# A change to a kernel

A Trainium2 kernel in raw Bass. Each change is traced through the code before it is run; then its result is given, and at the end why.

## The inputs

From the reference program:

~~~python
kernel_name = 'mk_decoder_preln_d2_seqx_r8_7fb845'
~~~

The reference program's inputs, by name, type and shape:

~~~text
x: float32 [64, 64, 256]
ctx_2048: float32 [64, 64, 256]
L0_attn_mu_r: float32 [256]
L0_attn_mu_k: float32 [256]
L0_attn_mu_v: float32 [256]
L0_attn_wkv_w: float32 [256]
L0_attn_wkv_u: float32 [256]
L0_attn_Wr: float32 [256, 256]
L0_attn_Wk: float32 [256, 256]
L0_attn_Wv: float32 [256, 256]
L0_attn_Wo: float32 [256, 256]
L0_xattn_w_in: float32 [192, 64]
L0_xattn_b_in: float32 [192]
L0_xattn_w_out: float32 [64, 64]
L0_xattn_b_out: float32 [64]
L0_xattn_w_ct: float32 [64, 64]
L0_xattn_b_ct: float32 [64]
L0_ffn_w_gate_up: float32 [2048, 256]
L0_ffn_w_proj: float32 [256, 1024]
L1_attn_Wq: float32 [256, 256]
L1_attn_bq: float32 [256]
L1_attn_Wk: float32 [256, 256]
L1_attn_bk: float32 [256]
L1_attn_Wv: float32 [256, 256]
L1_attn_bv: float32 [256]
L1_attn_Wo: float32 [256, 256]
L1_attn_bo: float32 [256]
L1_ffn_Wr: float32 [256, 8]
L1_ffn_Wg: float32 [8, 256, 256]
L1_ffn_Wu: float32 [8, 256, 256]
L1_ffn_Wd: float32 [8, 256, 256]
~~~

## The kernel

This version passes the check below. Parts that the changes do not touch are left out, as marked.

~~~python
from contextlib import ExitStack
import numpy as np
import concourse.bass as bass
from concourse import mybir
F32 = mybir.dt.float32
BF16 = mybir.dt.bfloat16
ALU = mybir.AluOpType
ACT = mybir.ActivationFunctionType
AX = mybir.AxisListType
P = 128
SEQS, T, D = 64, 64, 256
PAIRS = SEQS * T // P
NT = D // P
S2 = P // T
HW = 8
HD = T // HW
NH = 16
DH = D // NH
BAND = 64
WIN = P + BAND
# ... lines 21 to 23 left out
PARTS_R = 2
# ... lines 25 to 32 left out
C_CAUSAL = C_BAND + 2 * WIN
# ... lines 34 to 43 left out
C_TOKEN = C_SPARE + BLOCKS
C_SELECT = C_TOKEN + 2 * (PAIRS // PARTS_R)
C_ALL = C_SELECT + 4 * P
def constant_table():
# ... lines 48 to 52 left out
    for mt in range(NT):
        i = mt * P + row[:, None]
        j = mt * BAND + np.arange(WIN)[None, :]
        c[:, C_BAND + mt * WIN:C_BAND + (mt + 1) * WIN] = np.where(abs(i - j) <= BAND, 0.0, -BIG)
# ... lines 57 to 64 left out
    for to in range(P):
        head, d = divmod(to, 8)
        g, b, a = head // 4, head // 2 % 2, head % 2
        c[32 * g + 16 * a + d, C_SELECT + b * P + to] = 1.0
        c[32 * g + 16 * a + 8 + d, C_SELECT + (2 + b) * P + to] = 1.0
# ... lines 70 to 78 left out
def nth(run, per, k):
    return run * per + k
def wait(eng, sem, value):
    if isinstance(value, int) and value <= 0:
        return
    eng.wait_ge(sem, value)
# ... lines 85 to 100 left out
        self.ps = ctx.enter_context(nc.psum_tensor("ps", [P, 8, 512], F32))
# ... lines 102 to 114 left out
def normalise(nc, v, core, out, p, width=1):
    last = None
    for w in range(width):
        last = nc.vector.tensor_scalar(out[:, w, :] if width > 1 else out,
# ... lines 119 to 123 left out
        self.core = core
# ... lines 125 to 139 left out
def begin_loads(core, name, loads):
    landed = core.nc.alloc_semaphore(name=name)
    with core.nc.Block() as block:
        @block.sync
        def _(sp):
            for to, of in loads:
                sp.dma_start(to, of).then_inc(landed, 16)
    return landed, 16 * len(loads)
def load_x(core, x_dram, const_dram, first, others, zeros, tiles):
    nc = core.nc
    parts, each = 4, PAIRS // 4
    with ExitStack() as ctx:
# ... lines 152 to 162 left out
        with nc.Block() as block:
            @block.sync
            def _(sp):
                sp.dma_start(core.c[:], const_dram).then_inc(consts, 16)
                for to, of in first:
                    sp.dma_start(to, of).then_inc(weights[0], 16)
# ... lines 169 to 178 left out
            def _(a):
# ... lines 180 to 182 left out
                for i in range(1, len(tiles), 2):
                    a.wait_ge(turned, i + 1)
                    to, of = copy_tile(i)
                    nc.scalar.activation(to, of, ACT.Copy).then_inc(copied[1], 1)
# ... lines 187 to 201 left out
            def _(g):
                g.wait_ge(cleared, len(zeros))
                for to, of in others:
                    g.dma_start(to, of).then_inc(weights[1], 16)
# ... lines 206 to 212 left out
def wide_attention(core, name, ctx_dram, w=None):
    nc, c, ps = core.nc, core.c, core.ps
    banded = w is not None
    NHS = S2 * HW
    width = WIN if banded else D
    RING = 2
    LEAD = 3
# ... lines 220 to 227 stand in the diff
    PARTS = 3
    R_MAX = 96
    MX = HW * NT
    with ExitStack() as ctx:
        def sb(n, shape, dt=F32):
# ... lines 233 to 243 left out
        qp = [[sb(f"qp{u}{s}", [P, HW, D], BF16) for s in range(S2)] for u in range(2)]
        kp = [[sb(f"kp{u}{s}", [P, HW, D], BF16) for s in range(S2)] for u in range(2)]
        mx = [sb(f"mx{s}", [P, MX]) for s in range(S2)]
# ... lines 247 to 249 left out
        ident16 = sb("ident16", [P, P], BF16)
        vs = [sb(f"vs{u}", [P, NHS, NT, COLS]) for u in range(2)]
        pr = [sb(f"pr{r}", [P, NT, D]) for r in range(2 * QUAD)]
        o_sb = sb("o", [P, 2, D])
        rden = sb("rden", [P, D])
        on = sb("on", [P, D])
        if banded:
            band16 = sb("band16", [P, NT, WIN], BF16)
            masked = sb("masked", [P, NT, WIN], BF16)
# ... lines 259 to 268 left out
        scores, maxed, max_parts, max_turned, max_kept = (sem(n) for n in ("scores", "maxed", "max_parts", "max_turned", "max_kept"))
        scores_t, exped, multiplied, o_kept, aligned, normal = (sem(n) for n in ("scores_t", "exped", "multiplied", "o_kept", "aligned", "normal"))
        gated_mm, gated, out_mm = (sem(n) for n in ("gated_mm", "gated", "out_mm"))
        def idx(p, j):
            return nth(p, NHS, j)
        def run(p, s):
# ... lines 275 to 280 stand in the diff
            @block.sync
            def _(sp):
                def load_context(p, u):
                    if banded:
                        wait(sp, gated, 2 * (p - 1))
                        to = enc[u][:]
# ... lines 287 to 290 left out
                def store(p, u):
# ... lines 292 to 295 left out
                    at = 0
                    for part, n in Q_ROWS:
                        src = parts[:, 0, part, :].rearrange("p (a d) -> p a d", a=1).broadcast_to([P, n, D])
                        sp.dma_start(scratch[u][0, :, at:at + n, :], src).then_inc(stored[u], 16)
                        at += n
                    at = 0
                    for n in K_ROWS:
                        sp.dma_start(scratch[u][1, :, at:at + n, :], parts[:, 1, 0:n, :]).then_inc(stored[u], 16)
                        at += n
                def place(p, u, s):
                    if s == 0:
                        sp.wait_ge(stored[u], by_parity(p, u, 96))
                    wait(sp, scores_t, idx(p - 2, HW * (s + 1)))
                    for m, to in enumerate((qp, kp)):
# ... lines 310 to 312 left out
                def place_maxima(p, u, s):
                    sp.wait_ge(max_kept, run(p, s) + 1)
                    rows = qp[u][s][R_MAX:R_MAX + PARTS, :, :].rearrange("r h (m n) -> r (h m) n", n=P)
# ... lines 316 to 340 left out
                    load_context(2, 0)
                place_maxima(0, 0, 0)
                over(sp, PAIRS, step)
            @block.tensor
            def _(pe):
                def make_scores(p, u, j):
# ... lines 347 to 357 stand in the diff
                    if h == 0:
                        pe.wait_ge(rows_in[u][s], by_parity(p, u, 16))
                    wait(pe, exped, idx(p, j) - RING + 1)
                    for nt in range(NT):
                        lo = nt * BAND if banded else 0
                        out = ps[:, BANK_T + j % RING, nt * D:nt * D + width]
                        mm = nc.tensor.matmul(out, kp[u][s][:, h, nt * P:(nt + 1) * P], qp[u][s][:, h, lo:lo + width],
                                              start=True, stop=not banded)
                        if banded:
                            mm = nc.tensor.matmul(out, ident16[:], band16[:, nt, :], start=False, stop=True)
                    mm.then_inc(scores_t, 1)
                def multiply(p, u, part):
                    t, nt = divmod(part, NT)
                    if nt == 0:
                        pe.wait_ge(exped, idx(p, QUAD * (t + 1)))
                    if part == 0:
                        pe.wait_ge(vo_ready, p + 1)
                        wait(pe, o_kept, p)
                    first = t % 2 == 0 and nt == 0
                    q = slice(0, D) if first or not banded else slice(nt * BAND, nt * BAND + WIN)
                    for g in range(QUAD):
                        out = ps[g * COLS:(g + 1) * COLS, BANK_O, t // 2 * D + q.start:t // 2 * D + q.stop]
# ... lines 380 to 394 stand in the diff
                    wait(pe, max_kept, run(p - 2, 0) + 1)
                    nc.tensor.matmul(ps[:, BANK_PREP, 0:D], w["q"], xn[u][:], start=True, stop=True)
                    nc.tensor.matmul(ps[:, BANK_PREP, D:2 * D], w["k"], xn[u][:], start=True, stop=True).then_inc(projected, 1)
                def make_values(p, u):
                    wait(pe, max_kept, run(p, 0))
                    if banded:
                        if p == 0:
                            pe.wait_ge(qk_ready, 2)
                        for nt in range(NT):
                            mm = nc.tensor.matmul(ps[:, BANK_PREP, nt * P:(nt + 1) * P], xn[u][:, nt * P:(nt + 1) * P], w["v"],
                                                  start=True, stop=True)
                    else:
                        pe.wait_ge(landed[u], by_parity(p, u))
                        wait(pe, vo_ready, p)
                        for nt in range(NT):
                            mm = nc.tensor.transpose(ps[:, BANK_PREP, nt * P:(nt + 1) * P], qk[u][:, 1, nt * P:(nt + 1) * P], core.ident)
                    mm.then_inc(v_made, 1)
                def turn_maxima(p, s):
# ... lines 413 to 418 left out
                    nc.tensor.transpose(ps[:, BANK_PREP, 0:P // 2].bitcast(BF16), mparts[:], ident16[:]).then_inc(max_turned, 1)
                def gate_product(p):
                    pe.wait_ge(normal, nth(p, 3, 3))
                    wait(pe, fin.made, nth(p - 1, 3, 1))
                    nc.tensor.matmul(ps[:, BANK_END, 0:D], w["out"], on[:], start=True, stop=True).then_inc(gated_mm, 1)
                def out_product(p):
                    pe.wait_ge(gated, nth(p, 2, 2))
                    nc.tensor.matmul(ps[:, BANK_END, 0:D], w["ct"], y[:], start=True, stop=True).then_inc(out_mm, 1)
                def step(p, u, first, last):
                    for j in range(NHS):
                        ahead = next_head(p, u, j + RING)
                        if there(ahead[0]):
                            make_scores_t(*ahead)
                        ahead = next_head(p + 1, 1 - u, j + LEAD)
                        if there(ahead[0]):
                            make_scores(*ahead)
                        if j % 2 == 1 and j > 1:
# ... lines 436 to 443 stand in the diff
                            make_values(p + 1, 1 - u)
                        if not last and j == 8:
# ... lines 446 to 452 stand in the diff
                if banded:
                    project(0, 0)
                    project(1, 1)
                make_values(0, 0)
                pe.wait_ge(preset, 1)
# ... lines 458 to 461 left out
                if banded:
                    project(2, 0)
                for j in range(LEAD):
                    make_scores(1, 1, j)
                for j in range(RING):
# ... lines 467 to 473 stand in the diff
            @block.vector
            def _(v):
                def maxima(p, j):
# ... lines 477 to 494 stand in the diff
                        wait(v, v_made, p - 1)
                        normalise(nc, v, core, xn[u][:], p).then_inc(normed, 1)
                    else:
# ... lines 498 to 504 stand in the diff
                def normal_o(p):
                    v.wait_ge(normal, nth(p, 3, 2))
                    if banded:
                        wait(v, gated_mm, p)
                    else:
                        wait(v, fin.made, nth(p - 1, 3, 1))
                    nc.vector.tensor_tensor(on[:], ps[:, BANK_N, 0:D], rden[:], ALU.mult).then_inc(normal, 1)
                def gate_by_context(p, u):
                    v.wait_ge(gated_mm, p + 1)
                    nc.vector.tensor_scalar(gate[:], ps[:, BANK_END, 0:D], w["b_out"], 0.0, ALU.add, ALU.max).then_inc(gated, 1)
# ... lines 515 to 517 left out
                def new_x(p, u):
                    if banded:
                        v.wait_ge(out_mm, p + 1)
                        nc.vector.scalar_tensor_tensor(out=core.x[:, p, :], in0=ps[:, BANK_END, 0:D], scalar=w["b_ct"],
                                                       in1=core.x[:, p, :], op0=ALU.add, op1=ALU.add).then_inc(fin.made, 1)
                    else:
                        v.wait_ge(normal, nth(p, 3, 3))
                        nc.vector.tensor_tensor(core.x[:, p, :], on[:], core.x[:, p, :], ALU.add).then_inc(fin.made, 1)
                    fin.statistics(nc, v, p)
                def values(p, u):
                    v.wait_ge(v_made, p + 1)
                    wait(v, multiplied, TURNS * (p - 1))
                    for nt in range(NT):
                        src = ps[:, BANK_PREP, nt * P:(nt + 1) * P].rearrange("p (g a d) -> p g a d", a=2, d=HD)
# ... lines 532 to 534 left out
                        if banded:
                            ins = nc.vector.tensor_tensor(out, src, w["b_v"].rearrange("p (g a d) -> p g a d", a=2, d=HD), ALU.add)
                        else:
                            ins = nc.vector.tensor_copy(out, src)
                    ins.then_inc(vo_ready, 1)
                def step(p, u, first, last):
                    for j in range(NHS):
                        ahead = next_head(p + 1, 1 - u, j + LEAD)
                        if there(ahead[0]):
                            maxima(ahead[0], ahead[2])
                        if j == 4 and not last:
# ... lines 546 to 556 stand in the diff
                        if j == 14 and not first and banded:
                            new_x(p - 1, 1 - u)
                normalise_q(0, 0)
                normalise_q(1, 1)
                nc.vector.memset(mparts[:], 0.0)
                nc.vector.tensor_copy(ident16[:], core.ident)
                if banded:
                    nc.vector.tensor_copy(band16[:].rearrange("p a b -> p (a b)"), c[:, C_BAND:C_BAND + NT * WIN])
                for u in range(2):
                    for s in range(S2):
                        ins = nc.vector.memset(qp[u][s][:].rearrange("p h d -> p (h d)"), 0.0)
                ins.then_inc(preset, 1)
                for u in range(2):
                    ins = nc.vector.memset(vs[u][:].rearrange("p a b c -> p (a b c)"), 0.0)
                ins.then_inc(preset, 1)
                v.wait_ge(preset, 2)
                for u in range(2):
                    for nt in range(NT):
                        base = vs[u][:, 0, nt, HD:2 * HD]
                        head = NT * COLS
                        ins = nc.vector.memset(bass.AP(base.tensor, base.offset, [list(base.ap[0]), [2 * head, NHS // 2], [head + 2 * HD, 2], [1, HD]]), 1.0)
                if banded:
                    for r in range(2 * QUAD):
                        for nt in range(NT):
                            lo = WIN if nt == 0 else 0
                            ins = nc.vector.memset(pr[r][:, nt, lo:lo + D - WIN], 0.0)
                ins.then_inc(preset, 1)
# ... lines 584 to 591 left out
                for half in range(2):
                    reciprocal_sums(PAIRS - 1, half)
# ... lines 594 to 598 left out
            def _(a):
                def exponentials(p, j):
                    a.wait_ge(scores_t, idx(p, j) + 1)
                    wait(a, multiplied, TURNS * p + 2 * (j // QUAD) - 2)
                    src = ps[:, BANK_T + j % RING, :].rearrange("p (a m) -> p a m", a=NT)[:, :, 0:width]
                    base = pr[j % (2 * QUAD)][:, 0, 0:width]
                    out = bass.AP(base.tensor, base.offset, [list(base.ap[0]), [D + (BAND if banded else 0), NT], [1, width]])
# ... lines 606 to 612 stand in the diff
                    wait(a, left_over, 2 * (p - 1))
                    nc.scalar.activation(qk[u][:, 0, :], ps[:, BANK_PREP, 0:D], ACT.Identity, bias=w["b_q"])
                    nc.scalar.activation(qk[u][:, 1, :], ps[:, BANK_PREP, D:2 * D], ACT.Identity, bias=w["b_k"]).then_inc(qk_ready, 1)
                def round_1(p, u):
                    if banded:
                        a.wait_ge(qk_ready, p + 1)
# ... lines 619 to 625 left out
                    a.wait_ge(left_over, 2 * p + 1)
                    nc.scalar.activation(parts[:, :, 1, :], rest[:], ACT.Copy).then_inc(rounded, 1)
                def keep_maxima(p, u, s):
                    a.wait_ge(max_turned, run(p, s) + 1)
                    if not (isinstance(p, int) and p < 1):
                        a.wait_ge(rows_in[1 - u][s], by_parity(p - 1, 1 - u, 16))
# ... lines 632 to 644 stand in the diff
                            if banded and j == 10:
                                projections(p + 3, 1 - u)
                            if j == (11 if banded else 7):
                                round_1(p + 3, 1 - u)
                            if j == (13 if banded else 9):
# ... lines 650 to 661 left out
                for j in range(RING):
                    exponentials(0, j)
                over(a, PAIRS, step)
                keep_o(PAIRS - 1)
            @block.gpsimd
            def _(g):
# ... lines 668 to 672 left out
                def split_maxima(p, s):
# ... lines 674 to 676 left out
                    g.wait_ge(maxed, idx(p, HW * (s + 1)))
                    nc.gpsimd.tensor_tensor(mparts[:, 0:MX], mx[s][:], one, ALU.mult).then_inc(max_parts, 1)
                    did(1)
                    nc.gpsimd.tensor_tensor(mrest[:], mx[s][:], mparts[:, 0:MX], ALU.subtract).then_inc(max_parts, 1)
# ... lines 681 to 693 left out
                for u in range(2):
                    for s in range(S2):
                        ins = nc.gpsimd.memset(kp[u][s][:].rearrange("p h d -> p (h d)"), -1.0)
                ins.then_inc(k_preset, 1)
# ... lines 698 to 706 left out
def wide_weights(core, w, w_in, b_in, w_out, b_out, w_ct, b_ct, stage):
    loads, zeros, tiles = [], [], []
    def twice(n, of):
        nat = core.sb(f"wide_{n}_rows", [P, P], ctx=stage)
        zeros.append(nat[:])
        for s in range(S2):
            loads.append((nat[s * T:(s + 1) * T, s * T:(s + 1) * T], of))
# ... lines 714 to 720 left out
    col = lambda v, lo: v[lo:lo + T].rearrange("(p a) -> p a", a=1)
    for n, of, lo in (("b_q", b_in, 0), ("b_k", b_in, T), ("b_out", b_out, 0), ("b_ct", b_ct, 0)):
        for s in range(S2):
            loads.append((w[n][s * T:(s + 1) * T, :], col(of, lo)))
# ... lines 725 to 736 left out
def gated_mlp(core, name, chunks, gate_w, up_w, down_w, router=None, out_dram=None, landed=None):
    nc, c, ps = core.nc, core.c, core.ps
    moe = router is not None
    C = chunks
    BANK_G, BANK_D, BANK_X, BANK_L = 0, 2, 4, 5
    TURN, EVAC, ROUTE = (2, 3, 4) if moe else (0, 0, 2)
    with ExitStack() as ctx:
# ... lines 744 to 775 left out
        def idx(p, j):
            return nth(p, C, j)
        with nc.Block() as block:
            @block.tensor
            def _(pe):
# ... lines 781 to 786 left out
                def gate_up(p, u, j):
# ... lines 788 to 792 left out
                    wait(pe, hidden, 2 * (idx(p, j) - 1))
# ... lines 794 to 800 left out
                def down(p, u, j):
                    pe.wait_ge(hidden, 2 * (idx(p, j) + 1))
                    if moe:
                        wait(pe, added, idx(p, j) - 1)
                        bank, start, stop = BANK_D + j % 2, True, True
                    else:
                        if j == 0:
                            wait(pe, fin.made, nth(p - 2, 3, 1))
                        bank, start, stop = BANK_D + u, j == 0, j == C - 1
                    for ft in range(2):
                        mm = nc.tensor.matmul(ps[:, bank, 0:D], h[j % 2][:, ft * P:(ft + 1) * P], down_w(j, ft),
# ... lines 812 to 848 left out
            def _(a):
# ... lines 850 to 859 left out
                def tanh(p, j):
                    a.wait_ge(gu_made, idx(p, j) + 1)
# ... lines 862 to 885 left out
            def _(v):
                def make_hidden(p, j):
                    v.wait_ge(tanhed, idx(p, j) + 1)
                    nc.vector.scalar_tensor_tensor(out=tg[j % 2][:], in0=th[j % 2][:], scalar=1.0, in1=ps[:, BANK_G + j % 2, 0:D],
                                                   op0=ALU.add, op1=ALU.mult).then_inc(hidden, 1)
                    v.wait_ge(hidden, 2 * idx(p, j) + 1)
                    if not moe:
                        wait(v, downed, idx(p, j) - 1)
# ... lines 894 to 903 left out
                def add_expert(p, u, j):
                    v.wait_ge(downed, idx(p, j) + 1)
# ... lines 906 to 909 left out
                    else:
                        v.wait_ge(added, idx(p, j))
# ... lines 912 to 914 left out
                def route_max(p):
                    v.wait_ge(logits, p + 1)
                    nc.vector.tensor_reduce(lmax[:], ps[:, BANK_L, 0:E8], AX.X, ALU.max, negate=True).then_inc(routed, 1)
                def route(p, u):
                    v.wait_ge(route_exp, p + 1)
                    steps = [
# ... lines 921 to 926 left out
                        lambda: nc.vector.tensor_reduce(rank[:], ahead[:], AX.X, ALU.add),
                        lambda: nc.vector.scalar_tensor_tensor(out=chosen[:], in0=rank[:], scalar=1.5, in1=prob[:], op0=ALU.is_lt, op1=ALU.mult),
                        lambda: nc.vector.tensor_reduce(csum[:], chosen[:], AX.X, ALU.add),
# ... lines 930 to 942 left out
                def new_x(p, u):
                    v.wait_ge(inv_made, p + 1)
                    v.wait_ge(downed, idx(p, C))
# ... lines 946 to 988 left out
            if moe:
                @block.sync
                def _(sp):
                    def step(p, u, first, last):
                        sp.wait_ge(added, idx(p, C))
# ... lines 994 to 997 left out
            else:
                @block.gpsimd
                def _(g):
                    def step(p, u, first, last):
                        for j in range(C):
# ... lines 1003 to 1005 left out
                            g.wait_ge(hidden, 2 * (idx(p, j) + 1))
# ... lines 1007 to 1032 left out
def ternary_weights(core, ctx, nat, landed):
    nc, ps = core.nc, core.ps
# ... lines 1035 to 1039 left out
    with ExitStack() as stage:
        sb = lambda n, shape, dt=F32: core.sb(f"tern_{n}", shape, dt, ctx=stage)
        half = sb("half", [P, sets, wide], BF16)
# ... lines 1043 to 1052 left out
        for r in range(gu_rows):
            for kt in range(NT):
                at = r * D + kt * P
                tiles.append((gu_t[:, kt, r * P:(r + 1) * P], at // wide, at % wide))
# ... lines 1057 to 1062 left out
        with nc.Block() as block:
            @block.vector
            def _(v):
                nc.vector.tensor_copy(ident[:], core.ident).then_inc(id_made, 1)
                for i in range(sets):
                    done = lambda k: v.wait_ge(steps, nth(i, PER, k))
                    v.wait_ge(halved, i + 1)
                    nc.vector.tensor_reduce(total[:], groups(half[:, i, :]), AX.X, ALU.add, apply_absolute_value=True).then_inc(steps, 1)
# ... lines 1071 to 1076 left out
                    nc.vector.tensor_tensor(groups(up[:]), groups(half[:, i, :]), spread(thr[:]), ALU.is_gt)
                    nc.vector.tensor_tensor(groups(dn[:]), groups(half[:, i, :]), spread(nthr[:]), ALU.is_lt).then_inc(steps, 1)
# ... lines 1079 to 1084 left out
            def _(g):
                for i in range(sets):
                    g.wait_ge(steps, nth(i, PER, PER))
                    wait(g, added, 2 * i)
                    nc.gpsimd.tensor_tensor(diff[:], wh[i % 2][:], half[:, i, :], ALU.subtract).then_inc(added, 1)
                    g.wait_ge(added, 2 * i + 1)
                    nc.gpsimd.tensor_tensor(quant[:, i, :], half[:, i, :], diff[:], ALU.add).then_inc(added, 1)
            @block.tensor
            def _(pe):
                pe.wait_ge(id_made, 1)
                for n, (_, i, at) in enumerate(tiles):
                    pe.wait_ge(added, 2 * (i + 1))
                    wait(pe, copied, n - 7)
                    nc.tensor.transpose(ps[:, n % 8, 0:P // 2].bitcast(BF16), quant[:, i, at:at + P], ident[:]).then_inc(turned, 1)
            @block.scalar
            def _(a):
                a.wait_ge(*landed)
                for i in range(sets):
                    nc.scalar.activation(half[:, i, :], nat[:, i, :], ACT.Copy).then_inc(halved, 1)
# ... lines 1104 to 1107 left out
def load_experts(core, ctx, wr, wg, wu, wd):
# ... lines 1109 to 1112 left out
    for t in range(NT):
        for m, of in enumerate((wg, wu)):
            loads.append((gu[:, t, :, m * D:(m + 1) * D], of[:, t * P:(t + 1) * P, :].rearrange("e k f -> k e f")))
# ... lines 1116 to 1144 left out
def routed_experts(core, name, experts, regions, out_dram, landed, free):
    nc, c, ps = core.nc, core.c, core.ps
    router, gu, down = experts
    x_in, y_out = regions
    PP = PAIRS // PARTS_R
# ... lines 1150 to 1153 left out
    BANK_G, BANK_X, BANK_H, BANK_D, BANK_L, BANK_P = 0, 2, 4, 5, 6, 7
# ... lines 1155 to 1169 left out
    EACH = PP // QUARTERS
    SUMMED = {BLOCKS + 14 + i: i for i in range(PP)}
    with ExitStack() as ctx:
# ... lines 1173 to 1180 left out
        first, second = (sb(n, [P, GROUPS, G, E8]) for n in ("first", "second"))
        sel = sb("sel", [P, GROUPS, G, E8], BF16)
        before, ones = (sb(n, [P, P], BF16) for n in ("before", "ones"))
# ... lines 1184 to 1188 left out
        at = [sb(f"at{k}", [P, PAIRS], I32) for k in range(2)]
# ... lines 1190 to 1214 left out
        def of(n):
# ... lines 1216 to 1234 left out
        with nc.Block() as block:
            @block.sync
            def _(sp):
                def load_block(n):
                    part, b = of(n)
# ... lines 1240 to 1251 left out
                def store_out(part, q):
                    at = part * PP + q * EACH
                    sp.wait_ge(summed, 2 * (at + EACH))
                    sp.dma_start(out_dram.rearrange("(n s) t d -> (s t) n d", s=S2)[:, at:at + EACH, :], core.x[:, at:at + EACH, :]).then_inc(left, 16)
# ... lines 1256 to 1266 left out
            def _(pe):
# ... lines 1268 to 1336 left out
                def expert_of(n):
                    part, b = of(n)
# ... lines 1339 to 1417 left out
            def _(v):
# ... lines 1419 to 1424 left out
                def less_maximum(g):
                    did = lambda k: v.wait_ge(routed, ROUTED * g + k)
                    v.wait_ge(logits, G * (g + 1))
                    nc.vector.tensor_reduce(lmax[:], rows(BANK_L), AX.X, ALU.max).then_inc(routed, 1)
                    did(1)
                    tt(z[:], rows(BANK_L), wide(lmax), ALU.subtract).then_inc(routed, 1)
                def ranks(g):
                    did = lambda k: v.wait_ge(routed, ROUTED * g + k)
                    v.wait_ge(route_exp, g + 1)
                    nc.vector.tensor_reduce(lsum[:], ex[:], AX.X, ALU.add).then_inc(routed, 1)
# ... lines 1435 to 1449 left out
                    nc.vector.tensor_reduce(rank[:], beats[:], AX.X, ALU.add).then_inc(routed, 1)
# ... lines 1451 to 1455 left out
                def choices(g):
# ... lines 1457 to 1459 left out
                    nc.vector.tensor_reduce(csum[:], chosen[:], AX.X, ALU.add).then_inc(routed, 1)
# ... lines 1461 to 1469 left out
                    nc.vector.tensor_reduce(row[0][:, mine, D + 1], t1[:], AX.X, ALU.add).then_inc(routed, 1)
                    did(19)
                    nc.vector.tensor_reduce(row[1][:, mine, D + 1], t2[:], AX.X, ALU.add).then_inc(routed, 1)
# ... lines 1473 to 1478 left out
                    nc.vector.tensor_reduce(at_f[0][:, mine], t1[:], AX.X, ALU.add).then_inc(routed, 1)
                    did(23)
                    nc.vector.tensor_reduce(at_f[1][:, mine], t2[:], AX.X, ALU.add).then_inc(routed, 1)
                def block_table(part):
# ... lines 1483 to 1492 left out
                    nc.vector.tensor_reduce(n_blocks[:], over_start[:], AX.X, ALU.add).then_inc(tabled, 1)
# ... lines 1494 to 1496 left out
                    nc.vector.tensor_reduce(ends[:], upto[:], AX.X, ALU.add).then_inc(tabled, 1)
# ... lines 1498 to 1501 left out
                    nc.vector.tensor_reduce(expert_f[:], past[:], AX.X, ALU.add).then_inc(tabled, 1)
# ... lines 1503 to 1512 left out
                    nc.vector.tensor_reduce(start[0][:], s1[:], AX.X, ALU.add).then_inc(tabled, 1)
                    did(12)
                    nc.vector.tensor_reduce(start[1][:], s2[:], AX.X, ALU.add).then_inc(tabled, 1)
# ... lines 1516 to 1520 left out
                    nc.vector.tensor_copy(at[0][:, mine], start[0][:]).then_inc(tabled, 1)
                    did(16)
                    nc.vector.tensor_copy(at[1][:, mine], start[1][:]).then_inc(tabled, 1)
# ... lines 1524 to 1599 left out
def time_mixing(core, name, weights, mu, decay, bonus):
    nc, ps = core.nc, core.ps
    wr, wk, wv, wo = weights
    UNITS = PAIRS // 2
    Q = 2 * S2
    R = NT * Q
    L = T + 1
    NEG = -1e38
    BANK_X, BANK_R, BANK_K, BANK_V, BANK_O = 0, 1, 2, 3, 4
# ... lines 1609 to 1613 left out
    with ExitStack() as ctx:
# ... lines 1615 to 1621 left out
        kp = [sb(f"kp{u}", [P, R, L]) for u in range(2)]
# ... lines 1623 to 1633 left out
        projected, kept, maxima, diffs, exps, sums, share = (
            sem(n) for n in ("projected", "kept", "maxima", "diffs", "exps", "sums", "share"))
        out_mm, made, rstd = sem("out_mm"), sem("made"), sem("rstd")
        now = lambda t: t[:, :, 1:L]
        before = lambda t: t[:, :, 0:T]
# ... lines 1639 to 1642 left out
        with nc.Block() as block:
            @block.tensor
            def _(pe):
# ... lines 1646 to 1653 left out
                def project(q, u):
                    pe.wait_ge(x_ready, q + 1)
                    wait(pe, kept, nth(q, KEPT, 0))
                    for m, (w, bank) in enumerate(((wr, BANK_R), (wk, BANK_K), (wv, BANK_V))):
                        for ht in range(NT):
                            of = slice(ht * P, (ht + 1) * P)
# ... lines 1660 to 1666 left out
                def output(q, u):
                    pe.wait_ge(sums, nth(q, SUMS, 8))
# ... lines 1669 to 1686 left out
            def _(a):
# ... lines 1688 to 1691 left out
                def keep_products(q, u):
                    a.wait_ge(projected, q + 1)
                    wait(a, diffs, nth(q - 2, DIFFS, 4))
                    nc.scalar.activation(now(kp[u]), rows(BANK_K), ACT.Copy).then_inc(kept, 1)
                    wait(a, share, nth(q - 2, SHARE, 1))
                    nc.scalar.activation(vk[u][:], rows(BANK_V), ACT.Copy).then_inc(kept, 1)
                    wait(a, sums, nth(q - 2, SUMS, 6))
                    nc.scalar.activation(er[u][:], rows(BANK_R), ACT.Exp, scale=-1.0).then_inc(kept, 1)
                def exponentials(q):
                    a.wait_ge(diffs, nth(q, DIFFS, 1))
                    wait(a, sums, nth(q - 1, SUMS, 3))
                    for ht in range(NT):
                        ins = nc.scalar.activation(e1b[:, ht * Q:(ht + 1) * Q, 1:L], a1[:, ht * Q:(ht + 1) * Q, :], ACT.Exp, bias=wneg[:, ht:ht + 1])
                    ins.then_inc(exps, 1)
# ... lines 1706 to 1708 left out
                    wait(a, sums, nth(q - 1, SUMS, 4))
# ... lines 1710 to 1712 left out
                    for ht in range(NT):
                        ins = nc.scalar.activation(e2[:, ht * Q:(ht + 1) * Q, :], b2[:, ht * Q:(ht + 1) * Q, :], ACT.Exp, bias=bonus[:, ht:ht + 1])
                    ins.then_inc(exps, 1)
# ... lines 1716 to 1731 left out
            def _(v):
                def tt(out, x0, x1, op):
                    return nc.vector.tensor_tensor(out, x0, x1, op)
                def running_maxima(q, u):
                    v.wait_ge(kept, nth(q, KEPT, 1))
                    wait(v, diffs, nth(q - 1, DIFFS, 3))
                    nc.vector.tensor_tensor_scan(flat(top), flat(dec), flat(kp[u]), NEG, ALU.add, ALU.max).then_inc(maxima, 1)
                def output_maxima(q, u):
                    v.wait_ge(maxima, 2 * q + 1)
                    wait(v, diffs, nth(q - 1, DIFFS, 4))
                    for ht in range(NT):
                        r = slice(ht * Q, (ht + 1) * Q)
                        ins = nc.vector.scalar_tensor_tensor(out=pm[:, r, :], in0=kp[u][:, r, 1:L], scalar=bonus[:, ht:ht + 1],
                                                             in1=top[:, r, 0:T], op0=ALU.add, op1=ALU.max)
                    ins.then_inc(maxima, 1)
                def recurrence(q, u):
                    did = lambda k: v.wait_ge(sums, nth(q, SUMS, k))
                    v.wait_ge(exps, nth(q, EXPS, 2))
                    v.wait_ge(kept, nth(q, KEPT, 2))
                    tt(now(ev), now(e2b), vk[u][:], ALU.mult).then_inc(sums, 1)
                    did(1)
                    wait(v, share, nth(q - 1, SHARE, 2))
                    nc.vector.tensor_tensor_scan(flat(aa), flat(e1b), flat(ev), 0.0, ALU.mult, ALU.add).then_inc(sums, 1)
                    nc.vector.tensor_tensor_scan(flat(bb), flat(e1b), flat(e2b), 0.0, ALU.mult, ALU.add).then_inc(sums, 1)
                    v.wait_ge(exps, nth(q, EXPS, 3))
                    did(2)
                    tt(n1[:], e1[:], before(aa), ALU.mult).then_inc(sums, 1)
                    did(4)
                    v.wait_ge(share, nth(q, SHARE, 1))
                    tt(num[:], n1[:], n2[:], ALU.add).then_inc(sums, 1)
                def ratio(q, u):
                    did = lambda k: v.wait_ge(sums, nth(q, SUMS, k))
                    v.wait_ge(share, nth(q, SHARE, 3))
                    v.wait_ge(kept, nth(q, KEPT, 3))
                    nc.vector.scalar_tensor_tensor(out=flat(dd), in0=flat(er[u]), scalar=1.0, in1=flat(den), op0=ALU.add, op1=ALU.mult).then_inc(sums, 1)
                    did(6)
                    nc.vector.reciprocal(rd[:], dd[:]).then_inc(sums, 1)
                    did(7)
                    tt(y[u][:], flat(num), flat(rd), ALU.mult).then_inc(sums, 1)
                def new_x(q, u):
# ... lines 1772 to 1774 left out
                    tt(x, ps[:, BANK_O, :].rearrange("p (w d) -> p w d", w=2), x, ALU.add).then_inc(made, 1)
                    did(1)
                    for w in range(2):
                        ins = nc.vector.bn_stats(bst[:, w, :], core.x[:, 2 * q + w, :])
                    ins.then_inc(made, 1)
                    did(2)
                    for w in range(2):
                        ins = nc.vector.bn_aggr(core.stat[:, 2 * q + w, :], bst[:, w, :])
# ... lines 1783 to 1803 left out
                for ht in range(NT):
                    ins = nc.vector.tensor_scalar(dec[:, ht * Q:(ht + 1) * Q, :], dec[:, ht * Q:(ht + 1) * Q, :], wneg[:, ht:ht + 1], None, ALU.add)
# ... lines 1806 to 1810 left out
                for m, w in enumerate((wr, wk, wv)):
                    for kt in range(NT):
                        ins = nc.vector.tensor_scalar(w_now[m][:, kt, :], w[:, kt, :], mu[:, m, kt:kt + 1], None, ALU.mult)
                ins.then_inc(split, 1)
                v.wait_ge(split, 1)
                for m, w in enumerate((wr, wk, wv)):
                    ins = tt(w[:], w[:], w_now[m][:], ALU.subtract)
# ... lines 1818 to 1862 left out
def causal_attention(core, name, weights, b_q, b_k, b_v, b_o):
    nc, c, ps = core.nc, core.c, core.ps
    wq, wk, wv, wo = weights
    HP = NH // 2
    HALF, FOUR = P // 2, 4
    VW = 2 * DH + 2
    BANK_X, BANK_QK, BANK_V, BANK_S, BANK_T, BANK_O = 0, 1, 2, 3, 5, 7
    PAIR_OF = [ht * 4 + 2 * r + a for r in range(2) for ht in range(NT) for a in range(2)]
    SM = 2
    with ExitStack() as ctx:
# ... lines 1873 to 1884 left out
        ident16, causal16 = sb("ident16", [P, P], BF16), sb("causal16", [P, T], BF16)
# ... lines 1886 to 1894 left out
        multiplied, summed, normal, o_turned, o_ready, out_mm, biased = (
# ... lines 1896 to 1898 left out
        with nc.Block() as block:
            @block.tensor
            def _(pe):
# ... lines 1902 to 1937 left out
                def attend(p, u):
                    pe.wait_ge(exped, p + 1)
                    wait(pe, copied, p)
                    for hp in range(HP):
                        bank, o = BANK_T + hp // 4, hp % 4 * P
# ... lines 1943 to 1990 left out
            def _(a):
# ... lines 1992 to 1995 left out
                def keep_qk(p, u):
# ... lines 1997 to 2000 left out
                    for ot_ in range(NT):
                        o = (NT + ot_) * P
                        for a4 in range(FOUR):
                            ins = nc.scalar.activation(kmask[u][:, ot_, a4, :], ps[:, BANK_QK, o:o + P], ACT.Identity,
# ... lines 2005 to 2014 left out
                def keep_o(p):
                    a.wait_ge(o_turned, p + 1)
                    nc.scalar.activation(ot[:].rearrange("p a b -> p (a b)"), ps[:, BANK_X, D:2 * D], ACT.Copy).then_inc(o_ready, 1)
# ... lines 2018 to 2035 left out
            def _(v):
                def values(p, u):
                    v.wait_ge(v_made, p + 1)
                    wait(v, multiplied, p - 1)
                    for s in range(S2):
                        of = slice(s * T, (s + 1) * T)
                        for h2 in range(2):
                            cols = lambda t: t.rearrange("p (h w) -> p h w", w=2 * DH)[:, :, h2 * DH:(h2 + 1) * DH]
                            ins = nc.vector.tensor_tensor(vb[u][h2 * T:(h2 + 1) * T, s, :, h2 * DH:(h2 + 1) * DH],
# ... lines 2045 to 2055 left out
                def normal_o(p):
                    v.wait_ge(multiplied, p + 1)
                    of = ps[:, BANK_O, 0:HP * VW].rearrange("p (h w) -> p h w", w=VW)
# ... lines 2059 to 2088 left out
                for u in range(2):
                    ins = nc.vector.memset(vb[u][:].rearrange("p a b c -> p (a b c)"), 0.0)
# ... lines 2091 to 2116 left out
        core = Core(nc, ctx)
# ... lines 2118 to 2166 left out
~~~

## The check

Each version is built for the chip and then run in the instruction-level simulator with its race detector on. The run must end, and the outputs must be finite and agree with the reference within bounds. A version can fail by a data race, a semaphore race, a deadlock, NaN or inf, wrong values, a read of memory that it has not written, or a refusal by the build. The simulator fills memory that was never written with NaN and refuses most reads of bytes that still belong to an earlier tile.

## Change 1, to the kernel above

~~~diff
--- before.py
+++ after.py
@@ -220,8 +220,10 @@
     QUAD = 4
     QUADS = NHS // QUAD
     COLS = P // QUAD
-    BANK_S, BANK_T, BANK_O, BANK_N, BANK_PREP, BANK_END = 0, 2, 4, 5, 6, 7
+    BANK_T, BANK_O, BANK_N, BANK_PREP, BANK_END = 2, 4, 5, 6, 7
     TURNS = 2 * QUADS
+    ALIGNED = 4, 5
+    SCORES = (0, 1) if banded else (0, 1, BANK_END)
     Q_ROWS = ((0, 3), (1, 2), (2, 1))
     K_ROWS = 3, 2, 1
     ROWS = 6
@@ -275,6 +277,8 @@
             return nth(p, S2, s)
         def there(p):
             return not (isinstance(p, int) and p >= PAIRS)
+        def masked_by_product(h):
+            return h % 2 == 1
         def next_head(p, u, j):
             return (p, u, j) if j < NHS else (p + 1, 1 - u, j - NHS)
         with nc.Block() as block:
@@ -347,11 +351,15 @@
                     s, h = divmod(j, HW)
                     if h == 0:
                         pe.wait_ge(placed[u][s], by_parity(p, u, 64))
-                    wait(pe, maxed, idx(p, j) - RING + 1)
+                    wait(pe, maxed, idx(p, j) - len(SCORES) + 1)
                     for mt in range(NT):
                         lo = mt * BAND if banded else 0
-                        mm = nc.tensor.matmul(ps[:, BANK_S + j % RING, mt * D:mt * D + width], qp[u][s][0:R_MAX, h, mt * P:(mt + 1) * P],
-                                              kp[u][s][0:R_MAX, h, lo:lo + width], start=True, stop=True)
+                        out = ps[:, SCORES[idx(p, j) % len(SCORES)], mt * D:mt * D + width]
+                        by_product = banded and masked_by_product(h)
+                        mm = nc.tensor.matmul(out, qp[u][s][0:R_MAX, h, mt * P:(mt + 1) * P],
+                                              kp[u][s][0:R_MAX, h, lo:lo + width], start=True, stop=not by_product)
+                        if by_product:
+                            mm = nc.tensor.matmul(out, ident16[:], band16[:, mt, :], start=False, stop=True)
                     mm.then_inc(scores, 1)
                 def make_scores_t(p, u, j):
                     s, h = divmod(j, HW)
@@ -380,15 +388,16 @@
                         mm = nc.tensor.matmul(out, vs[u][:, QUAD * g + t, nt, :], pr[(QUAD * t + g) % (2 * QUAD)][:, nt, q],
                                               start=first, stop=(t % 2 == 1 and nt == NT - 1), tile_position=(0, g * COLS))
                     mm.then_inc(multiplied, 1)
-                def align(p):
-                    pe.wait_ge(o_kept, p + 1)
-                    wait(pe, normal, nth(p - 1, 3, 3))
-                    for sums in range(2):
-                        for half in range(2):
-                            at = C_SELECT + (2 * sums + half) * P
-                            mm = nc.tensor.matmul(ps[:, BANK_N, sums * D:(sums + 1) * D], c[:, at:at + P], o_sb[:, half, :],
-                                                  start=(half == 0), stop=(half == 1))
-                    mm.then_inc(aligned, 1)
+                def align(p, quarter):
+                    sums, half = 1 - quarter // 2, quarter % 2
+                    if quarter == 0:
+                        pe.wait_ge(o_kept, p + 1)
+                        wait(pe, normal, nth(p - 1, 3, 3))
+                    at = C_SELECT + (2 * sums + half) * P
+                    mm = nc.tensor.matmul(ps[:, BANK_N, sums * D:(sums + 1) * D], c[:, at:at + P], o_sb[:, half, :],
+                                          start=(half == 0), stop=(half == 1))
+                    if half == 1:
+                        mm.then_inc(aligned, 1)
                 def project(p, u):
                     pe.wait_ge(normed, p + 1)
                     wait(pe, qk_ready, p)
@@ -436,8 +445,9 @@
                             multiply(p, u, (j - 3) // 2)
                         elif j == 1 and not first:
                             multiply(p - 1, 1 - u, TURNS - 1)
-                        if j == 4 and not first:
-                            align(p - 1)
+                        if j in ALIGNED and not first:
+                            for half in range(2):
+                                align(p - 1, 2 * ALIGNED.index(j) + half)
                         if j == 0:
                             turn_maxima(p, 1)
                         if not last and j == 3:
@@ -446,7 +456,7 @@
                             turn_maxima(p + 1, 0)
                         if banded and j == 10 and there(p + 3):
                             project(p + 3, 1 - u)
-                        if banded and not first and j == 10:
+                        if banded and not first and j == 11:
                             gate_product(p - 1)
                         if banded and not first and j == 13:
                             out_product(p - 1)
@@ -467,7 +477,8 @@
                     make_scores_t(0, 0, j)
                 over(pe, PAIRS, step)
                 multiply(PAIRS - 1, 1, TURNS - 1)
-                align(PAIRS - 1)
+                for quarter in range(4):
+                    align(PAIRS - 1, quarter)
                 if banded:
                     gate_product(PAIRS - 1)
                     out_product(PAIRS - 1)
@@ -477,18 +488,19 @@
                     s, h = divmod(j, HW)
                     if h == 0:
                         wait(v, max_parts, nth(run(p - 1, s), 4, 4))
-                    if banded:
+                    if banded and not masked_by_product(h):
                         wait(v, maxed, idx(p, j))
                     v.wait_ge(scores, idx(p, j) + 1)
-                    if banded:
+                    bank = SCORES[idx(p, j) % len(SCORES)]
+                    if banded and not masked_by_product(h):
                         nc.vector.memset(tick[:], 0.0)
                         for mt in range(NT):
                             ins = nc.vector.tensor_tensor_reduce(
-                                out=masked[:, mt, :], in0=ps[:, BANK_S + j % RING, mt * D:mt * D + WIN], in1=band16[:, mt, :],
+                                out=masked[:, mt, :], in0=ps[:, bank, mt * D:mt * D + WIN], in1=band16[:, mt, :],
                                 scale=1.0, scalar=-BIG, op0=ALU.add, op1=ALU.max, accum_out=mx[s][:, h * NT + mt:h * NT + mt + 1])
                     else:
-                        ins = nc.vector.tensor_reduce(mx[s][:, h * NT:(h + 1) * NT], ps[:, BANK_S + j % RING, :].rearrange("p (m n) -> p m n", m=NT),
-                                                      AX.X, ALU.max)
+                        of = ps[:, bank, :].rearrange("p (m n) -> p m n", m=NT)[:, :, 0:width]
+                        ins = nc.vector.tensor_reduce(mx[s][:, h * NT:(h + 1) * NT], of, AX.X, ALU.max)
                     ins.then_inc(maxed, 1)
                 def normalise_q(p, u):
                     if banded:
@@ -498,7 +510,7 @@
                         wait(v, left_over, 2 * (p - 1))
                         normalise(nc, v, core, qk[u][:, 0, :], p).then_inc(normed, 1)
                 def reciprocal_sums(p, half):
-                    v.wait_ge(aligned, p + 1)
+                    v.wait_ge(aligned, nth(p, 2, 2))
                     wait(v, normal, nth(p - 1, 3, 3))
                     x = slice(half * P, (half + 1) * P)
                     nc.vector.reciprocal(rden[:, x], ps[:, BANK_N, D + half * P:D + (half + 1) * P]).then_inc(normal, 1)
@@ -546,11 +558,11 @@
                             values(p + 1, 1 - u)
                         if j == (5 if banded else 3) and there(p + 3):
                             normalise_q(p + 3, 1 - u)
-                        if j in (6, 7) and not first:
-                            reciprocal_sums(p - 1, j - 6)
-                        if j == 8 and not first:
+                        if j in (7, 8) and not first:
+                            reciprocal_sums(p - 1, j - 7)
+                        if j == 9 and not first:
                             normal_o(p - 1)
-                        if j == 10 and not first and not banded:
+                        if j == 11 and not first and not banded:
                             new_x(p - 1, 1 - u)
                         if j == 11 and not first and banded:
                             gate_by_context(p - 1, 1 - u)
@@ -606,7 +618,7 @@
                     nc.scalar.activation(out, src, ACT.Exp, scale=HD ** -0.5).then_inc(exped, 1)
                 def keep_o(p):
                     a.wait_ge(multiplied, TURNS * (p + 1))
-                    wait(a, aligned, p)
+                    wait(a, aligned, nth(p, 2, 0))
                     nc.scalar.activation(o_sb[:].rearrange("p a b -> p (a b)"), ps[:, BANK_O, :], ACT.Copy).then_inc(o_kept, 1)
                 def projections(p, u):
                     a.wait_ge(projected, p + 1)
@@ -632,13 +644,13 @@
                     nc.scalar.activation(mrow[s][:], ps[0:PARTS * MX, BANK_PREP, 0:P // 2].bitcast(BF16), ACT.Copy).then_inc(max_kept, 1)
                 def step(p, u, first, last):
                     for j in range(NHS):
+                        if j == 2 and not first:
+                            keep_o(p - 1)
                         ahead = next_head(p, u, j + RING)
                         if there(ahead[0]):
                             exponentials(ahead[0], ahead[2])
                         if j == 0:
                             keep_maxima(p, u, 1)
-                        if j == 2 and not first:
-                            keep_o(p - 1)
                         if j == 8 and not last:
                             keep_maxima(p + 1, 1 - u, 0)
                         if there(p + 3):
~~~

### Trace

1. The hunks, in order:
- Constants: `BANK_S` goes. `ALIGNED = 4, 5` and `SCORES` (banks 0, 1; unbanded also bank 7) arrive.
- `masked_by_product(h)` is true for odd h.
- `make_scores`: bank chosen by `idx(p, j) % len(SCORES)`, new `maxed` distance, and a second matmul adding `band16` on odd banded heads.
- `align` is split into quarters, so `aligned` rises by 2 per pair.
- PE step: two quarters each at j = 4 and 5; `gate_product` moves from j = 10 to 11; the tail loops over four quarters.
- `maxima`: odd banded heads take `tensor_reduce` over `width` columns, without the `maxed` wait.
- `reciprocal_sums`: wait on `nth(p, 2, 2)`; Vector calls move to j = 7, 8, 9 and 11.
- `keep_o`: wait on `nth(p, 2, 0)`; the call moves ahead of `exponentials` at j = 2.

2. Is a stale `BANK_S` left, or does bank 7 clash? The printed uses of `BANK_S` in `wide_attention` are all replaced. In the unbanded kind, bank 7 was `BANK_END`. Its printed users are `gate_product`, `out_product`, `gate_by_context` and the banded arm of `new_x`. Calls of the first two are under `if banded`; `gate_by_context` is called under `banded`. Unbanded `new_x` reads `on`, so bank 7 is free there.

3. Do PE and Vector agree on the bank? Both use `SCORES[idx(p, j) % len(SCORES)]` with `idx = 16p + j`. Banded: 16p is even, so the bank is j % 2, as before. Unbanded: p=0 j=0 gives bank 0, j=2 gives bank 7, j=15 gives 0; p=1 j=0 has idx 16 and gives 1; p=31 j=15 has idx 511 and gives 1. The sequence is continuous across pairs. Before writing head n, PE waits for `maxed >= n - 2`, meaning heads 0 to n-3 are read; head n-3 was the last user of that bank. The bank × quadrant rule holds. Banded gives n-1, covering head n-2.

4. Can the index be formed? A tuple needs a Python integer. `there` and `wait` test `isinstance(..., int)`, so p might be symbolic somewhere, in which case this lookup would be refused. The body of `over` is left out. The printed lines do not decide this; it stays as residual risk.

5. Does the product mask accumulate correctly? For an odd head, mt = 0: the first matmul has `start=True, stop=False` into columns 0:192, then `ident16.T @ band16[:, 0, :]` has `start=False`. Then mt = 1 writes columns 256:448 with `start=True`. The Trainium skill (PSUM) states that a first matmul clears written-bits over the whole bank, not the data. The mt = 0 group has had both its matmuls by then, and matmuls complete in program order, so nothing is lost. Contraction rows are 96 and then 128, while both write all 128 output partitions and 192 columns. Operands are BF16 in SBUF, which is legal.

6. Who writes `ident16` and `band16` before this read? Vector copies both ahead of the `qp` memsets whose last one increments `preset`, and PE has `pe.wait_ge(preset, 1)` before the left-out lines 458–461 and before `make_scores(1, 1, j)`. The Trainium skill describes VectorE as strict FIFO. The initial scores of pair 0 are not printed; the `preset` wait stands above that gap.

7. Does `maxima` read only written columns? `of` is `[P, 2, 256][:, :, 0:width]`. Banded reads 0:192 and 256:448, exactly what was written. Unbanded width is 256, the whole bank. The output `mx[s][:, 2h:2h+2]` has two columns for two mt values. Masked columns hold about -BIG and unmasked ones score + 0.0, so the maximum equals the former one.

8. Does dropping the `maxed` wait on odd heads open a race? The wait guarded `tick` and `masked`, which odd heads do not touch. Head 2 still waits for `maxed >= idx`, covering heads 0 and 1. Head 1's `tensor_reduce` writes `mx` columns 2:4, while head 0 writes 0:2 through `accum_out`: disjoint. Every head still increments `maxed` once on the same queue, and `split_maxima` waits for 8(s+1) heads.

9. `align` counts. Quarters 0 and 1 give sums = 1, halves 0 and 1; quarters 2 and 3 give sums = 0. Increments fall on quarters 1 and 3. At j = 5 the sums = 0 start clears bits over `BANK_N`, but the sums = 1 group is finished. `reciprocal_sums` for pair 0 waits for 2, so Vector does not read the bank while PE still writes it; pair 31 waits for 64, reached by the tail loop. `keep_o(p)` waits for 2p: 0 for p = 0, 62 for p = 31, thus every earlier `o_sb` read is over. PE rewrites `BANK_N` for p only after `normal >= 3p`, which is past the previous `normal_o`.

10. Does moving `keep_o` create a cycle? At scalar j = 2 of pair p it waits for `multiplied >= 8p`. That last multiply is issued at PE j = 1. Before it, PE makes transposed head 3, needing `exped` of heads 0 and 1, issued at scalar j = 14 and 15 of the preceding pair. It does not need head 4, the exponential now behind `keep_o`. Head 4 waits for `multiplied >= 8p`, already met. PE j = 3 then waits for `o_kept >= p`, supplied by this call, and heads 0 to 3, which come by scalar j = 1. No cycle results.

11. Do the shifted Vector calls meet their PE partners? Normals come at Vector j = 7, 8, 9, after PE j = 5. PE j = 11 `gate_product` needs `normal` from j = 9. Vector j = 9 needs the scores of head 12, issued at PE j = 9. Vector j = 11 needs head 14 scores, issued at PE j = 11 ahead of `gate_product`, and that write needs maxima only through head 12, done at Vector j = 9. Vector j = 11 then waits for `gated_mm`; PE j = 13 waits for `gated`. PE j = 10's `project` needs `normed` from Vector j = 5 and `max_kept` from scalar j = 8. All dependencies point backwards.

12. Buffer reuse under the shift: `rden` is rewritten only after `normal >= 3p`, and `on` only after `gated_mm >= p` (banded) or `fin.made` (unbanded). Unbanded `new_x` at j = 11 follows `normal_o` at j = 9 through its wait on `nth(p, 3, 3)`.

13. Forecast: no race, cycle or wrong value follows from the printed lines. The riskiest new access is the matmul into a rotating score bank, with bank 7 added; it is closed by `wait(pe, maxed, idx(p, j) - len(SCORES) + 1)`. The residual doubt is a symbolic p in the tuple index, which would be a build failure, with `over` not visible. A pass is expected.

Verdict before the run: it passes the check (chance of passing: 77 in 100).

### Result

The version passed the check. It also gave the right result on a Trainium2 chip.

## Why change 1 passed

A near version failed with a data race:

~~~text
PsumBankConflict: PSUM bank conflict (core 0): DVE READ(ps) and the earlier PE WRITE(ps) both use PSUM bank 5, partitions 0-31, and nothing orders them: the earlier instruction is PE instruction #846 and engine DVE is only synchronized with PE instructions through #834.
Prior Instruction I-3630 :  PE Matmult out=[dt.float32@ps_set+2560:[[4096, 128], [1, 256]]] in=[dt.float32@xattn0_o_set+256:[[512, 128], [1, 256]], dt.float32@const_sb_set+1225:[[1609, 128], [1, 128]]] start_tensor_calc=False stop_tensor_calc=True tile_size=(128, 128) tile_position=(0, 0)  update:S[xattn0_aligned]++1
[cut]
~~~

From that version to this one:

~~~diff
--- before.py
+++ after.py
@@ -223,5 +223,5 @@
     BANK_T, BANK_O, BANK_N, BANK_PREP, BANK_END = 2, 4, 5, 6, 7
     TURNS = 2 * QUADS
-    ALIGNED = 4, 5, 6, 7
+    ALIGNED = 4, 5
     SCORES = (0, 1) if banded else (0, 1, BANK_END)
     Q_ROWS = ((0, 3), (1, 2), (2, 1))
@@ -447,5 +447,6 @@
                             multiply(p - 1, 1 - u, TURNS - 1)
                         if j in ALIGNED and not first:
-                            align(p - 1, ALIGNED.index(j))
+                            for half in range(2):
+                                align(p - 1, 2 * ALIGNED.index(j) + half)
                         if j == 0:
                             turn_maxima(p, 1)
@@ -510,5 +511,5 @@
                         normalise(nc, v, core, qk[u][:, 0, :], p).then_inc(normed, 1)
                 def reciprocal_sums(p, half):
-                    v.wait_ge(aligned, nth(p, 2, 1))
+                    v.wait_ge(aligned, nth(p, 2, 2))
                     wait(v, normal, nth(p - 1, 3, 3))
                     x = slice(half * P, (half + 1) * P)
@@ -516,5 +517,4 @@
                 def normal_o(p):
                     v.wait_ge(normal, nth(p, 3, 2))
-                    v.wait_ge(aligned, nth(p, 2, 2))
                     if banded:
                         wait(v, gated_mm, p)
@@ -559,6 +559,6 @@
                         if j == (5 if banded else 3) and there(p + 3):
                             normalise_q(p + 3, 1 - u)
-                        if j in (6, 7) and not first:
-                            reciprocal_sums(p - 1, j - 6)
+                        if j in (7, 8) and not first:
+                            reciprocal_sums(p - 1, j - 7)
                         if j == 9 and not first:
                             normal_o(p - 1)
~~~

The place most easily broken is bank 5, `BANK_N`. `align` now increments `aligned` twice a pair: after quarter 1, when the sums in columns 256 to 511 are complete, and after quarter 3, when columns 0 to 255 are. `reciprocal_sums` reads only the first set, so a wait for one increment looks enough, but PE still writes the other half of the bank.

`v.wait_ge(aligned, nth(p, 2, 2))` keeps it right: pair 0 waits for 2, pair 31 for 64. The near version had `nth(p, 2, 1)` there and put the full wait only in `normal_o`. Its message shows a PE write at `ps_set+2560`, which is 5 × 512, column 0, from `o_set+256`: sums 0, half 1, the quarter that makes the second increment. DVE was synchronized only through PE #834, not #846. The message cuts off the reader; likely it is `reciprocal_sums`, since `normal_o` had the full wait.

The rule is in the message and in the Trainium skill on PSUM: engines must be ordered by bank and quadrant, and disjoint columns still collide. In the other direction, `wait(pe, normal, nth(p - 1, 3, 3))` holds PE's next write until `normal_o` has read the bank.

The trace in hindsight. Step 9 decided it: increments on quarters 1 and 3, and a wait for 2 before any Vector read of the bank. The counts 2, 64, 62 and 3p recompute. Step 4's doubt about a symbolic p in the `SCORES` lookup is settled by the result: the build accepted it. Step 6 left the unprinted initial scores of pair 0 open; the simulator run raised nothing there, and the chip gave the right result. Step 13 named the rotating score bank as the riskiest access; that closes too, but the run nearest to failure was in bank 5.

To carry over. When one completion increment is split into several for parts of a PSUM bank, check that every reader on another engine in the same bank and quadrant waits for the last of those writes, not merely for the columns it reads, or that the later write waits for the reader.
